# A change to a kernel

A Trainium2 kernel in raw Bass. Each change is traced through the code before it is run; then its result is given, and at the end why.

## The inputs

From the reference program:

~~~python
kernel_name = 'mk_vit_tower_d1_tok_img1024_r4_d2c3ae'
~~~

The reference program's inputs, by name, type and shape:

~~~text
x: float32 [16, 3, 96, 96]
L0_tok_W1: float32 [768, 256]
L0_tok_b1: float32 [256]
L0_tok_W2: float32 [256, 256]
L0_tok_b2: float32 [256]
L0_attn_w_norm_in: float32 [256]
L0_attn_w_norm_out: float32 [256]
L0_attn_router_w1: float32 [256, 128]
L0_attn_router_w2: float32 [128, 3]
L0_attn_router_b2: float32 [3]
L0_attn_ttt_w1: float32 [256, 64]
L0_attn_ttt_b1: float32 [64]
L0_attn_ttt_w2: float32 [64, 32]
L0_attn_ttt_b2: float32 [32]
L0_attn_lambdas: float32 [8]
L0_attn_slr_wq1: float32 [256, 32]
L0_attn_slr_wq2: float32 [256, 32]
L0_attn_slr_wk1: float32 [256, 32]
L0_attn_slr_wk2: float32 [256, 32]
L0_attn_slr_wv: float32 [256, 32]
L0_attn_slr_wo: float32 [32, 256]
L0_attn_slr_lam: float32 []
L0_attn_landmarks: float32 [64, 256]
L0_attn_mix_w: float32 [512, 256]
L0_attn_bus_compress: float32 [256, 128]
L0_attn_bus_expand: float32 [128, 256]
L0_attn_bus_publish: float32 [128, 128]
L0_ffn_W_fc: float32 [1024, 256]
L0_ffn_W_proj: float32 [256, 1024]
~~~

## The kernel

This version passes the check below. Parts that the changes do not touch are left out, as marked.

~~~python
from contextlib import ExitStack
import numpy as np
import concourse.bass as bass
from concourse import mybir
ALU = mybir.AluOpType
ACT = mybir.ActivationFunctionType
F32 = mybir.dt.float32
F32R = mybir.dt.float32r
AX = mybir.AxisListType
P = 128
D = 256
DF = D // P
B = 16
GRID = 6
S = GRID * GRID
T = B * S
# ... lines 17 to 21 left out
F = 1024
MF = F // P
# ... lines 24 to 29 left out
BETA, THRESHOLD, NUM_STEPS = 0.9, 1.0, 5
QUAD = 32
DX = D + 2
G_IMAGES = (10, 6)
G_TILES = (3, 2)
G_FIRST = (0, G_IMAGES[0])
G_TOKENS = tuple(n * S for n in G_IMAGES)
G_AT = (0, G_TOKENS[0])
NG = len(G_IMAGES)
NB = max(G_IMAGES)
NT = sum(G_TILES)
GT = max(G_TOKENS)
TILES = [(g, G_AT[g] + j * (G_TOKENS[g] // G_TILES[g]), G_TOKENS[g] // G_TILES[g])
         for g in range(NG) for j in range(G_TILES[g])]
# ... lines 44 to 49 stand in the diff
PACK_A = B2_AT + D
VEC = 3 * DF + 3 + 1
QK_AT = 0
V_AT = QK_AT + DF * P
R1_AT = V_AT + DF * DH
LW_AT = R1_AT + DF * P
R2_AT = LW_AT + DF * (SLOTS + DH)
WO_AT = R2_AT + 3
PACK_B = WO_AT + D
BUS_AT = 2 * DF * D
PACK_C = BUS_AT + D + BUS + D
def group_span(g):
    return slice(G_AT[g], G_AT[g] + G_TOKENS[g])
def spike_thresholds():
    f = np.float32
    def count(y):
        mem, spikes = f(0), 0
        for _ in range(NUM_STEPS):
            reset = f(mem - f(THRESHOLD) > 0)
            mem = f(f(f(BETA) * mem) + y) - reset * f(THRESHOLD)
            spikes += int(mem - f(THRESHOLD) > 0)
        return spikes
    steps = []
    for n in range(1, NUM_STEPS + 1):
# ... lines 74 to 82 left out
def build(nc, v_d, pw0_d, pw1_d, a_d, b_d, c_d, f_d, p_d, out_d):
    thresholds = spike_thresholds()
    ctx = ExitStack()
    with ctx:
# ... lines 87 to 90 left out
        W0 = D + G_TOKENS[0]
# ... lines 92 to 97 left out
        def patches_of(x, k, g):
            at = k * W0 + D if g == 0 else KP * W0 + k * G_TOKENS[1]
            return x[:, at:at + G_TOKENS[g]]
        hid_hi = pw_hi[:, 0:MF * T].rearrange("p (m n) -> p m n", m=MF)
        hid_lo = pw_lo[:, 0:MF * T].rearrange("p (m n) -> p m n", m=MF)
# ... lines 103 to 106 left out
        wf = pw[:, 0:DF * F]
        wp = pw[:, DF * F:DF * F + MF * D]
        wf_hi, wf_lo = sb("wf_hi", [P, DF * F], F32R), sb("wf_lo", [P, DF * F], F32R)
        wp_hi, wp_lo = sb("wp_hi", [P, MF * D], F32R), sb("wp_lo", [P, MF * D], F32R)
# ... lines 111 to 119 left out
        w_out = wb[:, WO_AT:PACK_B]
# ... lines 121 to 147 left out
        out2 = sb("out2", [P, NT, D])
# ... lines 149 to 153 left out
        Q_AT = [G_AT[g] + g * (HALF - S) for g in range(NG)]
        qs = sb("qs", [2 * DH, T + NG * (HALF - S)])
# ... lines 156 to 177 left out
        arc_m = sb("arc_m", [NB, NG])
        arc_b = sb("arc_b", [NB, NG])
        arc_e = sb("arc_e", [NB, NG, SLOTS])
        arc_s = sb("arc_s", [NB, NG])
        arc_r = sb("arc_r", [NB, NG])
        arc_p = sb("arc_p", [NB, NG, SLOTS])
# ... lines 184 to 188 left out
        rr = sb("rr", [P, NT])
        rms = sb("rms", [P, NT, D])
# ... lines 191 to 196 left out
        theta = sb("theta", [P, NUM_STEPS])
        thr = sb("thr", [P, G_TILES[0], NUM_STEPS])
        ve2 = sb("ve2", [P, NT])
        rs2 = sb("rs2", [P, NT])
        cent, yhat = rms, out2
        f_hi, f_lo = sb("f_hi", [P, DF, T], F32R), sb("f_lo", [P, DF, T], F32R)
        relu = sb("relu", [P, NBUF, GT])
        square = sb("square", [P, NBUF, GT])
        count, result = xhat, a
        image_row_f = relu[0:QUAD, 0, :]
        bank = [ctx.enter_context(nc.psum_tensor(f"bank{i}", [P, 512], F32)) for i in range(8)]
        def ps_z(g, m):
            return bank[2 * g + m][:, 0:G_TOKENS[g]]
# ... lines 210 to 217 left out
        ps_qk = [bank[0][:, 0:n] for n in G_TOKENS]
# ... lines 219 to 230 left out
        def ps_lg(g):
            return bank[5][:, B:4 * B].rearrange("p (j b) -> p j b", j=3)[:, :, images_of(g)]
        def ps_arc(g):
            return bank[4][0:G_IMAGES[g], 0:SLOTS]
        def ps_arct(g):
            return bank[4][0:SLOTS, SLOTS:SLOTS + G_IMAGES[g]]
        PT = [[(0, PAIRS_OF[0][0:3]), (1, PAIRS_OF[0][3:])], [(1, PAIRS_OF[1])]]
        def ps_pt(b, n):
            return bank[b][0:PAIR, 0:n * P].rearrange("p (j q) -> p j q", j=n)
# ... lines 240 to 249 stand in the diff
            b_, at = O_AT[t]
            return bank[b_][:, at:at + D]
        def ps_x(t):
            return bank[X_BANKS[t]][:, 0:DX]
        def ps_m(g, f):
            return bank[BUS_BANKS[g]][:, M_AT + f * NB:M_AT + f * NB + G_IMAGES[g]]
        def ps_row(g):
            return bank[BUS_BANKS[g]][:, ROW_AT:ROW_AT + DX]
        def ps_yt(t):
            return bank[YT_BANKS[t]][:, 0:D].rearrange("p (f n) -> p f n", f=DF)
        def ps_f(i):
            return bank[FC_BANKS[i % len(FC_BANKS)]][:, 0:G_TOKENS[i // MF]]
        def ps_y(i):
            t, _, cols, b_ = Y_PARTS[i]
            return bank[b_][0:TILES[t][2], 0:cols]
        names = """v_in warm_ready out2_ready row_ready row_taken a_in b_in c_in f_in p_in const_zero
        const_ready pad_ready lam_ready mixs_ready rw2b_ready w1lo_ready pwhi_ready pwlo_ready
        wfhi_ready wflo_ready wphi_ready wplo_ready z_ready hidden_ready h_ready h0_ready
# ... lines 268 to 271 left out
        sh_ready se_ready ssum_ready srec_ready sfac_ready neg_ready sp_ready probs_ready pt_ready
        pt_taken c_ready c_taken arc_ready arcm_ready arcb_ready arce_ready arcr_ready arcp_ready
        arct_ready arc_taken ssm_ready o_ready ssq_ready rve_ready rr_ready rms_ready h1p_ready
        m_ready mean_ready x_ready h1_ready stats2_ready mv2_ready ve2_ready rs2_ready yhat_ready
        yt_ready fhi_ready flo_ready fc_ready relu_ready square_ready hidhi_ready hidlo_pool
        hidlo_dve y_ready count_ready result_ready out_sem w1first_in w1first_hi row_zero row_base esum_ready emean_ready
        expand_ready theta_ready buslo_ready meanhi_ready rowlo_ready nm1_ready cent_ready msum_ready var2_ready
        thr_ready om_ready vet_ready""".split()
        s = {n: sem(n) for n in names}
        pw0_in = [sem(f"pw0_in{k}") for k in range(KP)]
# ... lines 282 to 289 stand in the diff
            sp_.dma_start(pw[:, 0:D], pw0_d[:, 0:D]).then_inc(s["w1first_in"], 16)
            for k in range(1, KP):
                sp_.dma_start(pw[:, k * W0:(k + 1) * W0], pw0_d[:, k * W0:(k + 1) * W0]).then_inc(pw0_in[k], 16)
            n = K1 * G_TOKENS[1]
            for h in range(2):
                sp_.dma_start(pw[:, G1 + h * n:G1 + (h + 1) * n], pw1_d[:, h * n:(h + 1) * n]).then_inc(pw1_in[h], 16)
                if h == 0:
                    sp_.dma_start(wa[:, :], a_d).then_inc(s["a_in"], 16)
            sp_.dma_start(wb[:, :], b_d).then_inc(s["b_in"], 16)
# ... lines 299 to 301 left out
            sp_.dma_start(wf[:, :], f_d).then_inc(s["f_in"], 16)
            sp_.dma_start(wp[:, :], p_d).then_inc(s["p_in"], 16)
            for i, (t, c0, cols, _) in enumerate(Y_PARTS[:-1]):
# ... lines 305 to 307 left out
            t, c0, cols, _ = Y_PARTS[-1]
            _, t0, n = TILES[t]
            half = cols // 2
            sp_.wait_ge(s["result_ready"], len(Y_PARTS))
            sp_.dma_start(out_d[t0:t0 + n, c0:c0 + half], result[0:n, t, c0:c0 + half]).then_inc(s["out_sem"], 16)
            sp_.wait_ge(s["out_sem"], 16 * (len(Y_PARTS) + 1))
        @block.gpsimd
        def _(pool):
# ... lines 316 to 327 left out
            for g in range(NG):
                at = Q_AT[g] + G_TOKENS[g]
# ... lines 330 to 333 left out
            for g in range(NG):
                t_, n_ = TILES_OF[g][0], TILES[TILES_OF[g][0]][2]
                part = image_sum[:, t_:t_ + G_TILES[g], :]
                g_.affine_select(out=part, in_=part, compare_op=ALU.is_ge, fill=0.0, base=G_AT[g],
                                 pattern=[[n_, G_TILES[g]], [-S, B]],
                                 channel_multiplier=1).then_inc(s["const_zero"], 1)
            pool.wait_ge(s["const_zero"], 4)
            for g in range(NG):
                t_, n_ = TILES_OF[g][0], TILES[TILES_OF[g][0]][2]
                part = image_sum[:, t_:t_ + G_TILES[g], :]
                g_.affine_select(out=part, in_=part, compare_op=ALU.is_ge, fill=0.0, base=S - 1 - G_AT[g],
                                 pattern=[[-n_, G_TILES[g]], [S, B]],
# ... lines 346 to 360 left out
            g_.tensor_scalar(one_minus_lam[:, :], lam, -1.0, 1.0, ALU.mult, ALU.add).then_inc(s["lam_ready"], 1)
# ... lines 362 to 370 left out
            g_.tensor_scalar(emean[:, :], esum[:, :], -1.0 / D, None, ALU.mult).then_inc(s["emean_ready"], 1)
            for j in range(NUM_STEPS):
# ... lines 373 to 377 left out
            def rms_power(t):
                n = TILES[t][2]
                pool.wait_ge(s["rve_ready"], t + 1)
                g_.tensor_tensor(rr[0:n, t:t + 1], rve[0:n, t:t + 1], minus_half[0:n, 0:1],
                                 ALU.pow).then_inc(s["rr_ready"], 1)
            def add_residual(t):
                n = TILES[t][2]
                pool.wait_ge(s["out2_ready"], t + 1)
                g_.tensor_scalar(om[0:n, t:t + 1], osum[0:n, t:t + 1], -1.0 / D, None,
                                 ALU.mult).then_inc(s["om_ready"], 1)
                g_.tensor_tensor(h1p[0:n, t, :], out2[0:n, t, :], h0[0:n, t, :], ALU.add).then_inc(s["h1p_ready"], 1)
# ... lines 389 to 391 left out
            def ln2_power(t):
                n = TILES[t][2]
                pool.wait_ge(s["ve2_ready"], t - G_TILES[0] + 1)
                g_.tensor_tensor(rs2[0:n, t:t + 1], ve2[0:n, t:t + 1], minus_half[0:n, 0:1],
                                 ALU.pow).then_inc(s["rs2_ready"], 1)
            def scaled_thresholds(t):
                n = TILES[t][2]
                pool.wait_ge(s["var2_ready"], t + 1)
                g_.tensor_scalar(ve2[0:n, t:t + 1], var2[0:n, t:t + 1], EPS_LN, None, ALU.add).then_inc(s["vet_ready"], 1)
# ... lines 401 to 414 stand in the diff
                pool.wait_ge(s["hidhi_ready"], i + 1)
                g_.tensor_tensor(hid_lo[:, m, group_span(g)], square[:, i % NBUF, 0:G_TOKENS[g]],
                                 hid_hi[:, m, group_span(g)].bitcast(F32),
                                 ALU.subtract).then_inc(s["hidlo_pool"], 1)
            for t in TILES_OF[0]:
                ln_power(t)
            for t in TILES_OF[1]:
                ln_power(t)
            wf_low(0)
            wf_low(1)
# ... lines 425 to 453 stand in the diff
            e = nc.scalar
            act.dma_start(pw[:, D:W0], pw0_d[:, D:W0]).then_inc(pw0_in[0], 16)
            act.dma_start(vec[:, :], v_d).then_inc(s["v_in"], 16)
            act.wait_ge(s["warm_ready"], 2)
            e.activation(loaded[:, 0:1], loaded[:, 1:2], ACT.Silu)
            for k in range(KP):
                at = slice(k * W0 + (D if k == 0 else 0), (k + 1) * W0)
                act.wait_ge(pw0_in[k], 16)
                e.activation(pw_hi[:, at], pw[:, at], ACT.Copy).then_inc(s["pwhi_ready"], 1)
            def patches_high(h):
                n1 = K1 * G_TOKENS[1]
# ... lines 465 to 467 left out
            def silu(g):
                for m in range(DF):
                    act.wait_ge(s["z_ready"], g * DF + m + 1)
                    e.activation(hidden[:, m, group_span(g)], ps_z(g, m), ACT.Silu,
# ... lines 472 to 488 left out
            def take_q(g):
                act.wait_ge(s["qk_ready"], g + 1)
                e.activation(qs[:, Q_AT[g]:Q_AT[g] + G_TOKENS[g]], ps_qk[g][0:2 * DH, :], ACT.Copy,
# ... lines 492 to 497 left out
            def router_hidden(g):
                act.wait_ge(s["r_ready"], g + 1)
                e.activation(rexp[:, images_of(g)], ps_hid(g), ACT.Exp, scale=-1.0 / S).then_inc(s["rexp_ready"], 1)
# ... lines 501 to 507 left out
            def exp_arc(g):
                nb = G_IMAGES[g]
                act.wait_ge(s["arcb_ready"], g + 1)
                e.activation(arc_e[0:nb, g, :], ps_arc(g), ACT.Exp, bias=arc_b[0:nb, g:g + 1],
                             scale=float(D) ** -0.5, accum_out=arc_s[0:nb, g:g + 1]).then_inc(s["arce_ready"], 1)
# ... lines 513 to 518 left out
            def squares(t):
# ... lines 520 to 523 left out
                e.activation(sqj[0:n, :], ps_o(t)[0:n, :], ACT.Square, scale=float(D) ** -0.5,
                             accum_out=ssq[0:n, t:t + 1]).then_inc(s["ssq_ready"], 1)
            def take_row(g):
                act.wait_ge(s["row_ready"], g + 1)
                e.activation(row[0:HALF, :], ps_row(g)[0:HALF, :], ACT.Copy).then_inc(s["row_taken"], 1)
# ... lines 529 to 539 left out
                e.activation(sqj[0:n, :], cent[0:n, t, :], ACT.Square, scale=float(D) ** -0.5,
                             accum_out=var2[0:n, t:t + 1]).then_inc(s["var2_ready"], 1)
            def take_k(g):
                act.wait_ge(s["qk_ready"], g + 1)
                e.activation(ks[:, group_span(g)], ps_qk[g][2 * DH:4 * DH, :], ACT.Copy).then_inc(s["k_taken"], 1)
            def bus_high(f):
                act.wait_ge(s["bus_ready"], f + 1)
                e.activation(bus_hi[:, f, :], ps_bus(f), ACT.Copy).then_inc(s["bus_taken"], 1)
            def f_high(t):
# ... lines 549 to 554 stand in the diff
            def relu_of(i):
                g = i // MF
                act.wait_ge(s["fc_ready"], i + 1)
                if i >= NBUF:
                    act.wait_ge(s["square_ready"], i - NBUF + 1)
                e.activation(relu[:, i % NBUF, 0:G_TOKENS[g]], ps_f(i), ACT.Relu).then_inc(s["relu_ready"], 1)
            def hid_high(i):
                g, m = divmod(i, MF)
                act.wait_ge(s["relu_ready"], i + 1)
                e.activation(hid_hi[:, m, group_span(g)], relu[:, i % NBUF, 0:G_TOKENS[g]],
# ... lines 565 to 592 left out
            e.activation(pub_exp[:, :], ps_pe, ACT.Copy).then_inc(s["pe_taken"], 1)
            take_q(0)
            e.activation(loaded[:, 0:1], loaded[:, 1:2], ACT.Exp)
            router_hidden(0)
            act.wait_ge(s["row_zero"], 3)
            for q in range(P // QUAD):
                e.activation(image_row[q * QUAD:(q + 1) * QUAD, :], image_row_f, ACT.Copy).then_inc(s["row_base"], 1)
            exps(0)
            normed(3)
# ... lines 602 to 621 stand in the diff
            take_q(1)
            take_k(1)
# ... lines 624 to 647 stand in the diff
                    squares(4)
            for t in TILES_OF[0]:
                variance(t)
            take_row(1)
            for t in TILES_OF[0]:
                make_h1(t)
            variance(3)
            variance(4)
            make_h1(3)
# ... lines 657 to 659 left out
            for i in range(MF, NG * MF):
                relu_of(i)
                hid_high(i)
            t, c0, cols, _ = Y_PARTS[-1]
            _, t0, n = TILES[t]
            act.wait_ge(s["result_ready"], len(Y_PARTS) + 1)
# ... lines 666 to 668 left out
        def _(pe):
# ... lines 670 to 674 left out
            def keep_warm(b_, n):
                for _ in range(n):
                    mm(bank[b_][:, :], warm[:, 0:P], warm[:, :], start=True, stop=True)
            def tokenizer_up(g, ks):
                def high_high(k):
# ... lines 680 to 683 left out
                    elif k % K1 == 0:
# ... lines 685 to 687 left out
                def high_low(k):
                    if g == 0:
                        pe.wait_ge(s["pwlo_ready"], k + 1)
                    elif k % K1 == 0:
# ... lines 692 to 727 left out
            def queries_keys(g):
                pe.wait_ge(s["xt_act"], TILES_OF[g][-1] + 1)
                pe.wait_ge(s["xt_dve"], G_TILES[0])
                if g >= 1:
                    pe.wait_ge(s["pt_taken"], 1)
                for k in range(DF):
                    last = mm(ps_qk[g], wqk[:, k, :], xT[:, k, group_span(g)],
# ... lines 735 to 767 left out
            def arc_logits(g):
                if g >= 1:
                    pe.wait_ge(s["arc_taken"], g)
                for k in range(DF):
                    last = mm(ps_arc(g), xT[:, k, G_AT[g] + S - 1:G_AT[g] + G_TOKENS[g]:S], lmwo[:, k, 0:SLOTS],
# ... lines 773 to 778 left out
            def transpose_probs(g):
                pe.wait_ge(s["probs_ready"], 2 * (g + 1))
# ... lines 781 to 794 left out
            def mixer(g, part, tiles=None):
# ... lines 796 to 798 left out
                for t in tiles or TILES_OF[g]:
                    _, t0, n = TILES[t]
                    for k in range(DF):
                        left, right = (xT, mix[:, DF + k, :]) if part == 0 else (ssm, mix_ssm[:, k, :])
                        mm(ps_o(t)[0:n, :], left[:, k, t0:t0 + n], right,
                           start=(part == 0 and k == 0 and O_AT[t][1] == 0), stop=False,
                           skip_group_check=True)
            def mixer_end(g):
                pe.wait_ge(s["c_taken"], g + 1)
                pe.wait_ge(s["arc_taken"], g + 1)
                for t in TILES_OF[g]:
                    _, t0, n = TILES[t]
                    last = mm(ps_o(t)[0:n, :], comb[:, t0:t0 + n], lmwo_mix[:, :],
# ... lines 812 to 814 left out
            def image_means(g, tiles=None):
                for t in tiles or TILES_OF[g]:
                    pe.wait_ge(s["out2_ready"], t + 1)
                    for f in range(DF):
                        n = TILES[t][2]
                        last = mm(ps_m(g, f), out2[0:n, t, f * P:(f + 1) * P],
                                  image_sum[0:n, t, G_FIRST[g]:G_FIRST[g] + G_IMAGES[g]],
                                  start=(t == TILES_OF[g][0] and f == 0), stop=(t == TILES_OF[g][-1]),
                                  skip_group_check=True)
                if t == TILES_OF[g][-1]:
                    last.then_inc(s["m_ready"], 1)
            def bus_rows(g):
                pe.wait_ge(s["mean_ready"], g + 1)
                pe.wait_ge(s["buslo_ready"], DF)
                for k in range(DF):
                    mm(ps_row(g), mean[:, k, :], bus_lo[:, k, :], start=(k == 0), stop=False)
                    last = mm(ps_row(g), mean[:, k, :], bus_hi[:, k, :], start=False, stop=(k == DF - 1))
                last.then_inc(s["row_ready"], 1)
# ... lines 833 to 841 left out
            def transpose_y(t):
                n = TILES[t][2]
                if t in TILES_OF[0]:
                    pe.wait_ge(s["cent_ready"], t + 1)
                else:
                    pe.wait_ge(s["yhat_ready"], t - G_TILES[0] + 1)
                source = cent if t in TILES_OF[0] else yhat
                transposes(lambda f: ps_yt(t)[:, f, :], source[:, t, :], n).then_inc(s["yt_ready"], 1)
            def mlp_up(i):
                g, m = divmod(i, MF)
                if m == 0:
# ... lines 853 to 860 stand in the diff
                    mm(ps_f(i), wf_hi[:, at], f_hi[:, k, group_span(g)], start=False, stop=False)
                if m == 0:
                    pe.wait_ge(s["flo_ready"], TILES_OF[g][-1] + 1)
                for k in range(DF):
                    at = slice(k * F + m * P, k * F + (m + 1) * P)
                    last = mm(ps_f(i), wf_hi[:, at], f_lo[:, k, group_span(g)], start=False, stop=(k == DF - 1))
                last.then_inc(s["fc_ready"], 1)
            def mlp_down(i, ms=range(MF)):
                t, c0, cols, _ = Y_PARTS[i]
                g, t0, n = TILES[t]
                if ms[0] == 0 and i == 2:
                    pe.wait_ge(s["msum_ready"], 4)
                elif ms[0] == 0 and i >= 4:
                    pe.wait_ge(s["result_ready"], i - 3)
# ... lines 875 to 882 stand in the diff
                        pe.wait_ge(s["wplo_ready"], m * D // WC + 1)
                    at = slice(m * D + c0, m * D + c0 + cols)
                    last = mm_split(ps_y(i), (hid_hi[:, m, t0:t0 + n], hid_lo[:, m, t0:t0 + n]),
                                    (wp_hi[:, at], wp_lo[:, at]), start=(m == 0), stop=(m == MF - 1))
                if ms[-1] == MF - 1:
                    last.then_inc(s["y_ready"], 1)
            pe.wait_ge(s["warm_ready"], 1)
            keep_warm(7, WARM)
# ... lines 891 to 905 left out
            pe.wait_ge(s["h0_ready"], G_TILES[0])
# ... lines 907 to 913 left out
            pe.wait_ge(s["pad_ready"], 2 + NG)
# ... lines 915 to 935 left out
            arc_transpose(0)
            mixer(0, 1, [1])
            router_up(1)
            mixer(0, 1, [2])
            mixer_end(0)
            router_logits(1)
            queries_keys(1)
            arc_logits(1)
# ... lines 944 to 957 stand in the diff
            pe.wait_ge(s["arce_ready"], NG)
# ... lines 959 to 975 stand in the diff
            mlp_down(0, range(4, MF))
            bus_rows(1)
            mlp_down(1, range(3))
            bus_spread(1)
            mlp_down(1, range(3, MF))
            mlp_down(2, range(2))
            transpose_y(3)
            mlp_down(2, range(2, 3))
            transpose_y(4)
            mlp_down(2, range(3, MF))
            for i in range(MF, 2 * MF):
# ... lines 987 to 990 left out
        def _(dve):
# ... lines 992 to 999 left out
            n1 = K1 * G_TOKENS[1]
# ... lines 1001 to 1005 left out
            def h0_add(t):
                n = TILES[t][2]
                dve.wait_ge(s["h_ready"], t + 1)
                v.tensor_tensor(h0[0:n, t, :], ps_h(t)[0:n, :], b2[0:n, :], ALU.add).then_inc(s["h0_ready"], 1)
# ... lines 1010 to 1017 left out
            def h0_var(t):
                n = TILES[t][2]
                dve.wait_ge(s["mv_ready"], t + 1)
                v.scalar_tensor_tensor(ve[0:n, t, :], var_scale[0:n, :], mv[0:n, t, 1:2], var_shift[0:n, :],
                                       ALU.mult, ALU.add).then_inc(s["ve_ready"], 1)
            def neg_mean(t):
                n = TILES[t][2]
                dve.wait_ge(s["rs_ready"], t + 1)
                v.tensor_scalar(nm[0:n, t, :], rs[0:n, t, :], mv[0:n, t, 0:1], -1.0,
                                ALU.mult, ALU.mult).then_inc(s["nm_ready"], 1)
            def take_xt(t):
                _, t0, n = TILES[t]
                dve.wait_ge(s["xt_ready"], t + 1)
                v.tensor_scalar(xT[:, 1, t0:t0 + n], ps_xt(t, 1)[:, 0:n], w_in[:, 1:2], None,
                                ALU.mult).then_inc(s["xt_dve"], 1)
            def take_k(g):
                dve.wait_ge(s["qk_ready"], g + 1)
                v.tensor_copy(ks[:, group_span(g)], ps_qk[g][2 * DH:4 * DH, :]).then_inc(s["k_taken"], 1)
            def route_of(g):
                for f in range(DF):
                    last = v.tensor_reduce(route[:, f, images_of(g)],
                                           xT[:, f, group_span(g)].rearrange("p (b s) -> p b s", s=S),
                                           AX.X, ALU.add)
# ... lines 1041 to 1052 left out
            def scan(g, f):
                v.tensor_tensor_scan(ssm[:, f, group_span(g)], lam_scan[:, f, 0:G_TOKENS[g]],
                                     xT[:, f, group_span(g)], 0.0, ALU.mult, ALU.add).then_inc(s["ssm_ready"], 1)
            def probs_factors(g):
                j0, n = PAIRS_OF[g][0], len(PAIRS_OF[g])
                dve.wait_ge(s["se_ready"], g + 1)
                v.tensor_reduce(ssum[:, :, j0:j0 + n], se[:, :, j0:j0 + n, :], AX.X, ALU.add).then_inc(s["ssum_ready"], 1)
                dve.wait_ge(s["ssum_ready"], g + 1)
                v.reciprocal(srec[:, :, j0:j0 + n], ssum[:, :, j0:j0 + n]).then_inc(s["srec_ready"], 1)
                dve.wait_ge(s["srec_ready"], g + 1)
                v.tensor_scalar(sfac[:, j0:j0 + n], srec[:, 1, j0:j0 + n], neg_lam[:, :], None,
                                ALU.mult).then_inc(s["sfac_ready"], 1)
            def make_probs(g):
                j0, n = PAIRS_OF[g][0], len(PAIRS_OF[g])
                v.tensor_tensor(sp[:, 0, j0:j0 + n, :], se[:, 0, j0:j0 + n, :],
                                srec[:, 0, j0:j0 + n].unsqueeze(2).to_broadcast([P, n, S]),
                                ALU.mult).then_inc(s["sp_ready"], 1)
                dve.wait_ge(s["sfac_ready"], g + 1)
                v.tensor_tensor(sp[:, 1, j0:j0 + n, :], se[:, 1, j0:j0 + n, :],
                                sfac[:, j0:j0 + n].unsqueeze(2).to_broadcast([P, n, S]),
                                ALU.mult).then_inc(s["sp_ready"], 1)
                dve.wait_ge(s["sp_ready"], 2 * (g + 1))
                for r in range(2):
                    rows = slice(r * HALF, (r + 1) * HALF)
                    v.tensor_tensor(probs[rows, j0:j0 + n, r * S:(r + 1) * S], sp[rows, 0, j0:j0 + n, :],
                                    sp[rows, 1, j0:j0 + n, :], ALU.add).then_inc(s["probs_ready"], 1)
            def router_hidden(g):
                js = images_of(g)
                dve.wait_ge(s["rexp_ready"], g + 1)
                v.tensor_scalar(rden[:, js], rexp[:, js], 1.0, None, ALU.add).then_inc(s["rden_ready"], 1)
                dve.wait_ge(s["rden_ready"], g + 1)
                v.reciprocal(rrec[:, js], rden[:, js]).then_inc(s["rrec_ready"], 1)
                dve.wait_ge(s["rrec_ready"], g + 1)
                v.scalar_tensor_tensor(rhid[:, js], ps_hid(g), 1.0 / S, rrec[:, js],
                                       ALU.mult, ALU.mult).then_inc(s["rhid_ready"], 1)
            def router_shift(g):
                js, nb = images_of(g), G_IMAGES[g]
                dve.wait_ge(s["lg_ready"], g + 1)
                v.tensor_tensor(lg[:, js, :], ps_lg(g).rearrange("p j b -> p b j"),
                                rb2.unsqueeze(1).to_broadcast([P, nb, 3]), ALU.add).then_inc(s["lg_added"], 1)
# ... lines 1093 to 1097 left out
            def router_gates(g):
                js = images_of(g)
                dve.wait_ge(s["lg_exp"], g + 1)
                v.tensor_reduce(lgs[:, js], lge[:, js, :], AX.X, ALU.add).then_inc(s["lg_sum"], 1)
                v.tensor_tensor(gsum[:, js], lge[:, js, 1], lge[:, js, 2], ALU.add).then_inc(s["lg_gsum"], 1)
                dve.wait_ge(s["lg_sum"], g + 1)
                v.reciprocal(lgr[:, js], lgs[:, js]).then_inc(s["lg_rec"], 1)
                dve.wait_ge(s["lg_rec"], g + 1)
                dve.wait_ge(s["lg_gsum"], g + 1)
                v.tensor_tensor(gate[:, js], gsum[:, js], lgr[:, js], ALU.mult).then_inc(s["gate_ready"], 1)
                v.tensor_tensor(p_full[:, js], lge[:, js, 2], lgr[:, js], ALU.mult).then_inc(s["pfull_ready"], 1)
            def arc_shift(g):
# ... lines 1110 to 1113 left out
                v.tensor_scalar(arc_b[0:nb, g:g + 1], arc_m[0:nb, g:g + 1], -float(D) ** -0.5, None,
                                ALU.mult).then_inc(s["arcb_ready"], 1)
            def arc_probs(g):
# ... lines 1117 to 1120 left out
                v.tensor_scalar(arc_p[0:nb, g, :], arc_e[0:nb, g, :], arc_r[0:nb, g:g + 1], None,
                                ALU.mult).then_inc(s["arcp_ready"], 1)
            def gated_arc(g):
                dve.wait_ge(s["arct_ready"], g + 1)
                dve.wait_ge(s["pfull_ready"], g + 1)
                v.tensor_tensor(comb[0:SLOTS, G_AT[g] + S - 1:G_AT[g] + G_TOKENS[g]:S], ps_arct(g),
                                p_full[0:SLOTS, images_of(g)], ALU.mult).then_inc(s["arc_taken"], 1)
            def gated_context(g):
# ... lines 1129 to 1131 left out
                v.tensor_tensor(comb[SLOTS:SLOTS + DH, group_span(g)].rearrange("p (b s) -> p b s", s=S),
                                ps_c(g).rearrange("p (b s) -> p b s", s=S),
                                gate[SLOTS:SLOTS + DH, b0:b0 + nb].unsqueeze(2).to_broadcast([DH, nb, S]),
                                ALU.mult).then_inc(s["c_taken"], 1)
            def rms_arg(t):
                n = TILES[t][2]
                dve.wait_ge(s["ssq_ready"], t + 1)
                v.tensor_scalar(rve[0:n, t:t + 1], ssq[0:n, t:t + 1], EPS_RMS, None,
                                ALU.add).then_inc(s["rve_ready"], 1)
# ... lines 1141 to 1153 stand in the diff
                sums = bank[BUS_BANKS[g]][:, M_AT:M_AT + DF * NB].rearrange("p (f b) -> p f b", f=DF)[:, :, 0:nb]
                dve.wait_ge(s["m_ready"], g + 1)
                v.tensor_scalar(mean[:, :, 0:nb], sums, 0.1 / S, None, ALU.mult).then_inc(s["meanhi_ready"], 1)
                dve.wait_ge(s["meanhi_ready"], g + 1)
                v.scalar_tensor_tensor(mean[:, :, QUAD:QUAD + nb], sums, 0.1 / S, mean[:, :, 0:nb].bitcast(F32),
                                       ALU.mult, ALU.subtract).then_inc(s["mean_ready"], 1)
            def bus_low(f):
                dve.wait_ge(s["bus_taken"], f + 1)
                v.tensor_tensor(bus_lo[:, f, :], ps_bus(f), bus_hi[:, f, :].bitcast(F32),
                                ALU.subtract).then_inc(s["buslo_ready"], 1)
# ... lines 1164 to 1167 left out
            def centered(t):
# ... lines 1169 to 1172 left out
                v.scalar_tensor_tensor(cent[0:n, t, :], ps_x(t)[0:n, 0:D], nm1[0:n, t:t + 1], h1p[0:n, t, :],
                                       ALU.add, ALU.add).then_inc(s["cent_ready"], 1)
# ... lines 1175 to 1179 left out
            def h1_var(t):
                n = TILES[t][2]
                dve.wait_ge(s["var2_ready"], t + 1)
                v.tensor_scalar(ve2[0:n, t:t + 1], var2[0:n, t:t + 1], EPS_LN, None, ALU.add).then_inc(s["ve2_ready"], 1)
            def make_yhat(t):
                n = TILES[t][2]
                dve.wait_ge(s["rs2_ready"], t - G_TILES[0] + 1)
                v.tensor_scalar(yhat[0:n, t, :], cent[0:n, t, :], rs2[0:n, t:t + 1], None,
                                ALU.mult).then_inc(s["yhat_ready"], 1)
            def f_low(t):
                _, t0, n = TILES[t]
                dve.wait_ge(s["fhi_ready"], t + 1)
                v.tensor_tensor(f_lo[:, :, t0:t0 + n], ps_yt(t)[:, :, 0:n], f_hi[:, :, t0:t0 + n].bitcast(F32),
                                ALU.subtract).then_inc(s["flo_ready"], 1)
# ... lines 1194 to 1211 stand in the diff
                n = TILES[t][2]
                count_, h1_, result_ = (x[0:n, t, c0:c0 + cols] for x in (count, h1, result))
                over = thr[0:n, t, j:j + 1] if t in TILES_OF[0] and j < NUM_STEPS else thresholds[min(j, NUM_STEPS - 1)]
                if j == 0:
                    dve.wait_ge(s["y_ready"], i + 1)
                    dve.wait_ge(s["thr_ready"], min(t + 1, G_TILES[0]))
                    v.tensor_scalar(count_, ps_y(i), over, None,
                                    ALU.is_gt).then_inc(s["count_ready"], 1)
                elif j < NUM_STEPS:
                    dve.wait_ge(s["count_ready"], NUM_STEPS * i + j)
                    v.scalar_tensor_tensor(count_, ps_y(i), over, count_,
                                           ALU.is_gt, ALU.add).then_inc(s["count_ready"], 1)
                else:
                    dve.wait_ge(s["h1_ready"], t + 1)
                    dve.wait_ge(s["count_ready"], NUM_STEPS * (i + 1))
                    v.scalar_tensor_tensor(result_, count_, 1.0 / NUM_STEPS, h1_,
                                           ALU.mult, ALU.add).then_inc(s["result_ready"], 1)
            def spikes(i, first=0, end=NUM_STEPS + 1):
                for j in range(first, end):
                    spike_step(i, j)
            def last_spikes(i):
                t, c0, cols, _ = Y_PARTS[i]
                n, half = TILES[t][2], cols // 2
                done = NUM_STEPS * i
                for j in range(NUM_STEPS + 1):
                    for h in range(2):
# ... lines 1238 to 1246 left out
                        elif j < NUM_STEPS:
                            dve.wait_ge(s["count_ready"], done + 2 * (j - 1) + h + 1)
                            v.scalar_tensor_tensor(count_, y_, thresholds[j], count_,
                                                   ALU.is_gt, ALU.add).then_inc(s["count_ready"], 1)
                        else:
                            dve.wait_ge(s["count_ready"], done + 2 * (j - 1) + h + 1)
                            v.scalar_tensor_tensor(result[0:n, t, at], count_, 1.0 / NUM_STEPS,
                                                   h1[0:n, t, at], ALU.mult, ALU.add).then_inc(s["result_ready"], 1)
            dve.wait_ge(s["v_in"], 16)
            v.tensor_scalar(neg_lam[:, :], slr_lam, -1.0, None, ALU.mult).then_inc(s["neg_ready"], 1)
# ... lines 1257 to 1271 left out
            dve.wait_ge(s["xt_act"], G_TILES[0])
            dve.wait_ge(s["xt_dve"], G_TILES[0])
# ... lines 1274 to 1280 left out
            router_hidden(0)
# ... lines 1282 to 1288 left out
            h0_moments(4)
            h0_var(4)
            probs_factors(0)
            neg_mean(4)
            dve.wait_ge(s["pad_ready"], 2 + NG)
            make_probs(0)
            router_shift(0)
            arc_shift(0)
            router_gates(0)
# ... lines 1298 to 1310 stand in the diff
            mixer_out(0)
            rms_arg(2)
            mixer_out(1)
            mixer_add(0)
            mixer_out(2)
            mixer_add(1)
# ... lines 1317 to 1354 stand in the diff
            centered(3)
            centered(4)
            token_mean(3)
            token_mean(4)
            h1_var(3)
            spikes(0, 2, 3)
            h1_var(4)
            make_yhat(3)
# ... lines 1363 to 1376 stand in the diff
                spike_step(t, j)
            spikes(3)
            last_spikes(4)
def lay_out(i):
    def chunks(w):
        w = np.asarray(w)
        return w.reshape(w.shape[0] // P, P, w.shape[1]).transpose(1, 0, 2)
    def flat(w):
# ... lines 1385 to 1393 left out
    arrays = {
        "vectors": np.concatenate([*cols, lam, rows(i["L0_attn_router_b2"], 3),
                                   rows(i["L0_attn_slr_lam"], 1)], axis=1),
        "patches0_w1": np.concatenate([chunks(i["L0_tok_W1"]), chunks(x)[:, :, 0:G_TOKENS[0]]], axis=2).reshape(P, -1),
        "patches1": chunks(x)[:, :, G_TOKENS[0]:].reshape(P, -1),
# ... lines 1399 to 1418 left out
~~~

## The check

Each version is built for the chip and then run in the instruction-level simulator with its race detector on. The run must end, and the outputs must be finite and agree with the reference within bounds. A version can fail by a data race, a semaphore race, a deadlock, NaN or inf, wrong values, a read of memory that it has not written, or a refusal by the build. The simulator fills memory that was never written with NaN and refuses most reads of bytes that still belong to an earlier tile.

## Change 1, to the kernel above

~~~diff
--- before.py
+++ after.py
@@ -44,6 +44,8 @@
 TILES_OF = [[t for t, tile in enumerate(TILES) if tile[0] == g] for g in range(NG)]
 PAIRS_OF = [range(G_FIRST[g] // 2, (G_FIRST[g] + G_IMAGES[g]) // 2) for g in range(NG)]
 NBUF = 3
+WF_ORDER = (0, 2, 1, 3)
+LOW_BY_DVE = (2, 5, 7, 8, 11, 14)
 WARM = 8
 WC = 512
 W2_AT, B2_AT = 0, DF * D
@@ -240,10 +242,10 @@
         def ps_c(g):
             return bank[(4, 5)[g]][SLOTS:SLOTS + DH, 0:G_TOKENS[g]]
         O_AT = [(2, 0), (2, D), (3, 0), (0, 0), (0, D)]
-        Y_PARTS = [(0, 0, D, 4), (1, 0, D, 5), (2, 0, D, 0), (3, 0, D, 7), (4, 0, D, 4)]
+        Y_PARTS = [(0, 0, D, 4), (1, 0, D, 5), (2, 0, D, 0), (3, 0, D, 1), (4, 0, D, 4)]
         X_BANKS = [2, 6, 3, 0, 7]
         YT_BANKS = [7, 4, 5, 1, 2]
-        FC_BANKS = [6, 2, 3]
+        FC_BANKS = [6, 2, 3, 7]
         BUS_BANKS = [5, 1]
         M_AT, ROW_AT = 64, P
         def ps_o(t):
@@ -282,8 +284,10 @@
         pw1_in = [sem(f"pw1_in{h}") for h in range(2)]
         K1 = KP // 2
         G1 = KP * W0
+        def by_dve(n):
+            return sum(i < n for i in LOW_BY_DVE)
         def by_pool(n):
-            return n - n // 3
+            return n - by_dve(n)
         block = ctx.enter_context(nc.Block())
         @block.sync
         def _(sp_):
@@ -401,14 +405,14 @@
                 pool.wait_ge(s["vet_ready"], t + 1)
                 g_.tensor_scalar(thr[0:n, t, :], theta[0:n, :], ve2[0:n, t:t + 1], None,
                                  ALU.mult).then_inc(s["thr_ready"], 1)
-            def low_part(w, hi, lo, c, hi_ready, lo_ready):
-                pool.wait_ge(hi_ready, c + 1)
+            def low_part(w, hi, lo, c, n, hi_ready, lo_ready):
+                pool.wait_ge(hi_ready, n + 1)
                 at = slice(c * WC, (c + 1) * WC)
                 g_.tensor_tensor(lo[:, at], w[:, at], hi[:, at].bitcast(F32), ALU.subtract).then_inc(lo_ready, 1)
-            def wf_low(c):
-                low_part(wf, wf_hi, wf_lo, c, s["wfhi_ready"], s["wflo_ready"])
+            def wf_low(n):
+                low_part(wf, wf_hi, wf_lo, WF_ORDER[n], n, s["wfhi_ready"], s["wflo_ready"])
             def wp_low(c):
-                low_part(wp, wp_hi, wp_lo, c, s["wphi_ready"], s["wplo_ready"])
+                low_part(wp, wp_hi, wp_lo, c, c, s["wphi_ready"], s["wplo_ready"])
             def hid_low(i):
                 g, m = divmod(i, MF)
                 pool.wait_ge(s["square_ready"], i + 1)
@@ -425,29 +429,30 @@
             wf_low(2)
             for t in TILES_OF[0]:
                 rms_power(t)
-            pool.wait_ge(s["out2_ready"], G_TILES[0])
             wf_low(3)
             for t in TILES_OF[0]:
                 add_residual(t)
-            for c in range(4):
-                wp_low(c)
+            wp_low(0)
+            wp_low(1)
+            wp_low(2)
+            pool.wait_ge(s["probs_ready"], 2 * NG)
             hid_low(0)
+            wp_low(3)
             hid_low(1)
             hid_low(3)
+            hid_low(4)
             rms_power(3)
             rms_power(4)
-            hid_low(4)
             hid_low(6)
             add_residual(3)
             add_residual(4)
-            hid_low(7)
             pool.wait_ge(s["theta_ready"], NUM_STEPS)
             for t in TILES_OF[0]:
                 scaled_thresholds(t)
             for t in TILES_OF[1]:
                 ln2_power(t)
             for i in range(MF, NG * MF):
-                if i % 3 != 2:
+                if i not in LOW_BY_DVE:
                     hid_low(i)
         @block.scalar
         def _(act):
@@ -549,6 +554,8 @@
                 _, t0, n = TILES[t]
                 act.wait_ge(s["yt_ready"], t + 1)
                 e.activation(f_hi[:, :, t0:t0 + n], ps_yt(t)[:, :, 0:n], ACT.Copy).then_inc(s["fhi_ready"], 1)
+            def wf_high(n):
+                high_part(wf, wf_hi, WF_ORDER[n], s["wfhi_ready"])
             def high_part(w, hi, c, ready):
                 at = slice(c * WC, (c + 1) * WC)
                 e.activation(hi[:, at], w[:, at], ACT.Copy).then_inc(ready, 1)
@@ -602,20 +609,20 @@
             take_v(0)
             take_xt(3)
             normed(4)
+            bus_high(0)
+            bus_high(1)
             take_xt(4)
             exp_router(0)
             exp_arc(0)
             take_probs(0, 0, 0)
             take_probs(1, 0, 1)
             act.wait_ge(s["f_in"], 16)
-            high_part(wf, wf_hi, 0, s["wfhi_ready"])
-            bus_high(0)
-            bus_high(1)
-            high_part(wf, wf_hi, 1, s["wfhi_ready"])
-            high_part(wf, wf_hi, 2, s["wfhi_ready"])
+            wf_high(0)
+            wf_high(1)
+            wf_high(2)
             router_hidden(1)
             layernorm(0)
-            high_part(wf, wf_hi, 3, s["wfhi_ready"])
+            wf_high(3)
             squares(0)
             squares(1)
             squares(2)
@@ -624,24 +631,24 @@
             layernorm(1)
             layernorm(2)
             exp_router(1)
+            exp_arc(1)
             act.wait_ge(s["p_in"], 16)
             high_part(wp, wp_hi, 0, s["wphi_ready"])
-            exp_arc(1)
+            take_row(0)
             exps(1)
-            take_row(0)
             take_v(1)
             high_part(wp, wp_hi, 1, s["wphi_ready"])
-            high_part(wp, wp_hi, 2, s["wphi_ready"])
             f_high(0)
             f_high(1)
             f_high(2)
-            high_part(wp, wp_hi, 3, s["wphi_ready"])
+            high_part(wp, wp_hi, 2, s["wphi_ready"])
             layernorm(3)
             layernorm(4)
+            high_part(wp, wp_hi, 3, s["wphi_ready"])
             for i in range(MF):
                 relu_of(i)
                 hid_high(i)
-                if i == 1:
+                if i == 2:
                     take_probs(2, 1, 0)
                 if i == 4:
                     squares(3)
@@ -853,8 +860,13 @@
                     pe.wait_ge(s["fhi_ready"], TILES_OF[g][-1] + 1)
                 if m == 0 and g == 0:
                     pe.wait_ge(s["msum_ready"], G_TILES[0])
-                if i >= len(FC_BANKS):
-                    pe.wait_ge(s["square_ready"], i - len(FC_BANKS) + 1)
+                before = i - len(FC_BANKS)
+                if before in LOW_BY_DVE:
+                    pe.wait_ge(s["hidlo_dve"], by_dve(before + 1))
+                elif before >= 0:
+                    pe.wait_ge(s["square_ready"], before + 1)
+                if g == 0 and m % (MF // 2) == 0:
+                    pe.wait_ge(s["wflo_ready"], 2 + 2 * (m // (MF // 2)))
                 for k in range(DF):
                     at = slice(k * F + m * P, k * F + (m + 1) * P)
                     mm(ps_f(i), wf_lo[:, at], f_hi[:, k, group_span(g)], start=(k == 0), stop=False)
@@ -875,8 +887,8 @@
                 for m in ms:
                     if t == TILES_OF[g][0]:
                         j = MF * g + m
-                        if j % 3 == 2:
-                            pe.wait_ge(s["hidlo_dve"], (j + 1) // 3)
+                        if j in LOW_BY_DVE:
+                            pe.wait_ge(s["hidlo_dve"], by_dve(j + 1))
                         else:
                             pe.wait_ge(s["hidlo_pool"], by_pool(j + 1))
                     if m * D % WC == 0 and t == 0:
@@ -944,14 +956,11 @@
             scores(1)
             mixer(1, 0, [3])
             pe.wait_ge(s["lg_added"], NG)
-            image_means(0, [0, 1])
+            image_means(0)
             mixer(1, 0, [4])
-            image_means(0, [2])
+            bus_rows(0)
             values(1)
-            keep_warm(3, 1)
-            bus_rows(0)
             mixer(1, 1, [3])
-            keep_warm(3, 1)
             pe.wait_ge(s["sh_ready"], 2)
             bus_spread(0)
             mixer(1, 1, [4])
@@ -959,17 +968,16 @@
             for t in TILES_OF[0]:
                 transpose_y(t)
             pe.wait_ge(s["v_taken"], NG)
-            keep_warm(1, 4)
-            pe.wait_ge(s["wflo_ready"], DF * F // WC)
+            keep_warm(1, 3)
             for i in range(MF):
                 mlp_up(i)
-                if i == 0:
+                if i == 1:
                     arc_transpose(1)
-                if i == 1:
+                if i == 2:
                     transpose_probs(1)
-                if i == 2:
+                if i == 3:
                     context(1)
-                if i == 3:
+                if i == 4:
                     mixer_end(1)
             mlp_down(0, range(4))
             image_means(1)
@@ -1141,13 +1149,13 @@
             def mixer_out(t):
                 n = TILES[t][2]
                 dve.wait_ge(s["rr_ready"], t + 1)
-                v.scalar_tensor_tensor(rms[0:n, t, :], ps_o(t)[0:n, :], rr[0:n, t:t + 1], w_out[0:n, :],
+                v.scalar_tensor_tensor(ps_o(t)[0:n, :], ps_o(t)[0:n, :], rr[0:n, t:t + 1], w_out[0:n, :],
                                        ALU.mult, ALU.mult).then_inc(s["rms_ready"], 1)
             def mixer_add(t):
                 n = TILES[t][2]
                 dve.wait_ge(s["rms_ready"], t + 1)
                 dve.wait_ge(s["a_ready"], t + 1)
-                v.scalar_tensor_tensor(out2[0:n, t, :], rms[0:n, t, :], 1.0, a[0:n, t, :], ALU.mult, ALU.add,
+                v.scalar_tensor_tensor(out2[0:n, t, :], ps_o(t)[0:n, :], 1.0, a[0:n, t, :], ALU.mult, ALU.add,
                                        accum_out=osum[0:n, t:t + 1]).then_inc(s["out2_ready"], 1)
             def take_mean(g):
                 nb = G_IMAGES[g]
@@ -1194,18 +1202,18 @@
             def square_of(i):
                 g = i // MF
                 dve.wait_ge(s["relu_ready"], i + 1)
-                if i >= NBUF and (i - NBUF) % 3 != 2:
-                    dve.wait_ge(s["hidlo_pool"], by_pool(i - NBUF + 1))
-                elif i >= NBUF:
-                    dve.wait_ge(s["hidlo_dve"], (i - NBUF + 1) // 3)
-                v.tensor_tensor(square[:, i % NBUF, 0:G_TOKENS[g]], ps_f(i),
-                                relu[:, i % NBUF, 0:G_TOKENS[g]], ALU.mult).then_inc(s["square_ready"], 1)
+                before = i - NBUF
+                if before in LOW_BY_DVE:
+                    dve.wait_ge(s["hidlo_dve"], by_dve(before + 1))
+                elif before >= 0:
+                    dve.wait_ge(s["hidlo_pool"], by_pool(before + 1))
+                to = ps_f(i) if i in LOW_BY_DVE else square[:, i % NBUF, 0:G_TOKENS[g]]
+                v.tensor_tensor(to, ps_f(i), relu[:, i % NBUF, 0:G_TOKENS[g]], ALU.mult).then_inc(s["square_ready"], 1)
             def hid_low(i):
                 g, m = divmod(i, MF)
                 dve.wait_ge(s["square_ready"], i + 1)
                 dve.wait_ge(s["hidhi_ready"], i + 1)
-                v.tensor_tensor(hid_lo[:, m, group_span(g)], square[:, i % NBUF, 0:G_TOKENS[g]],
-                                hid_hi[:, m, group_span(g)].bitcast(F32),
+                v.tensor_tensor(hid_lo[:, m, group_span(g)], ps_f(i), hid_hi[:, m, group_span(g)].bitcast(F32),
                                 ALU.subtract).then_inc(s["hidlo_dve"], 1)
             def spike_step(i, j):
                 t, c0, cols, _ = Y_PARTS[i]
@@ -1298,13 +1306,13 @@
             dve.wait_ge(s["xt_act"], NT)
             route_of(1)
             arc_probs(0)
+            bus_low(0)
+            bus_low(1)
             gated_context(0)
             gated_arc(0)
             scan(1, 0)
+            router_hidden(1)
             scan(1, 1)
-            router_hidden(1)
-            bus_low(0)
-            bus_low(1)
             dve.wait_ge(s["b_in"], 16)
             rms_arg(0)
             rms_arg(1)
@@ -1317,38 +1325,39 @@
             router_shift(1)
             mixer_add(2)
             arc_shift(1)
+            take_mean(0)
             shift_scores(1)
-            take_mean(0)
-            probs_factors(1)
             row_low(0)
-            router_gates(1)
             for t in TILES_OF[0]:
                 centered(t)
+            f_low(0)
+            f_low(1)
             for t in TILES_OF[0]:
                 token_mean(t)
+            f_low(2)
+            router_gates(1)
             arc_probs(1)
-            f_low(0)
-            f_low(1)
-            f_low(2)
+            probs_factors(1)
             make_probs(1)
             square_of(0)
             gated_arc(1)
             square_of(1)
             square_of(2)
             hid_low(2)
+            square_of(3)
             gated_context(1)
-            square_of(3)
             square_of(4)
+            square_of(5)
+            hid_low(5)
             rms_arg(3)
             rms_arg(4)
-            square_of(5)
+            square_of(6)
             mixer_out(3)
             mixer_out(4)
             mixer_add(3)
             mixer_add(4)
-            square_of(6)
-            hid_low(5)
             square_of(7)
+            hid_low(7)
             take_mean(1)
             row_low(1)
             spikes(0, 0, 2)
@@ -1363,14 +1372,15 @@
             spikes(0, 3, 4)
             make_yhat(4)
             spikes(0, 4)
+            spikes(1, 0, 1)
             f_low(3)
             f_low(4)
-            spikes(1)
-            later = [(2, j) for j in range(NUM_STEPS + 1)]
+            spikes(1, 1, 4)
+            later = [(1, j) for j in range(4, NUM_STEPS + 1)] + [(2, j) for j in range(NUM_STEPS + 1)]
             for i in range(MF, NG * MF):
                 square_of(i)
-                if i > MF and i % 3 == 0:
-                    hid_low(i - 1)
+                if i in LOW_BY_DVE:
+                    hid_low(i)
                 elif later:
                     spike_step(*later.pop(0))
             for t, j in later:
~~~

### Trace

**Step 1. Hunks in order.**
- Constants: `WF_ORDER = (0, 2, 1, 3)`, `LOW_BY_DVE = (2, 5, 7, 8, 11, 14)`.
- Banks: `Y_PARTS[3]` goes from bank 7 to 1; `FC_BANKS` gains bank 7.
- `by_dve` and `by_pool` count through the list.
- Pool: `low_part` takes `n`; `out2_ready` wait removed; `probs_ready` wait added; `hid_low(7)` dropped; `wp_low` and `rms_power` reordered.
- ACT: `wf_high`; `bus_high` earlier; `exp_arc(1)`, `take_row(0)` and wp parts moved; `take_probs(2, 1, 0)` at i=2.
- PE: bank-reuse waits, split `wflo_ready` wait, `mlp_down` waits, `bus_rows(0)` moved, warm matmuls removed, group-1 insertions one trip later.
- DVE: `mixer_out` writes PSUM in place; `square_of` writes `ps_f(i)` for listed i; `hid_low` reads `ps_f(i)`; many reorderings.

**Step 2. Counts.** Pool issues `hid_low` for 0, 1, 3, 4, 6, then 9, 10, 12, 13, 15. DVE issues 2, 5, 7, then 8, 11, 14. `by_pool(1)`=1, `by_pool(5)`=4, `by_pool(7)`=5, `by_pool(11)`=11-4=7 and `by_pool(16)`=10, each matching its place. `by_dve(3)`=1, `by_dve(8)`=3, `by_dve(9)`=4, `by_dve(15)`=6 match too. Each of `hidlo_pool` and `hidlo_dve` has a single incrementing engine.

**Step 3. Square slots.** Slot i%3 is reused. For i=10 the wait is `hidlo_dve`≥3 for 7, yet 7 never wrote slot 1; the last user is 4, read by Pool. Is that read covered? `square_of(7)` waits `hidlo_pool`≥`by_pool(5)`=4 although it writes PSUM, and it precedes 10 on the same queue. Covered. i=9 waits pool 5 (for 6), i=12 waits 6 (for 9), i=13 waits 7 (for 10), i=15 waits 8 (for 12). Slot 2 is never written: 2, 5, 8, 11, 14 are all listed.

**Step 4. Legality of in-place PSUM.** `v.tensor_tensor(to, ps_f(i), relu...)` has one PSUM input, an SBUF input and an fp32 PSUM output. `hid_low` reads `ps_f(i)` and SBUF `hid_hi`. `mixer_add` reads `ps_o(t)` and SBUF `a`. The Trainium skill's PSUM page allows VectorE one PSUM tensor input and 4-byte writes, so these are legal. Dependent reads wait on `square_ready` or `rms_ready`.

**Step 5. ps_f banks.** i maps to 6, 2, 3, 7 by i%4.
- mlp_up(3), bank 7: the former tenant is `ps_yt(0)`. `mlp_up(0)` waits `flo_ready`≥3, so `f_low(0)` has read it.
- mlp_up(6), before=2: `hidlo_dve`≥1. mlp_up(7), before=3: `square_ready`≥4. Pool does not read `ps_f`, so that is enough.
- `bus_spread(1)` writes `ps_x(4)` in bank 7, where `ps_f(7)` is now read by DVE `hid_low(7)`. The preceding `mlp_down(0, range(4, MF))` waits `hidlo_dve`≥3 at j=7. Ordered.
- `transpose_y(4)` writes bank 2 after i=5: the same wait covers 5.
- mlp_up(8), bank 6: `square_ready`≥5. mlp_up(9), bank 2, held `ps_yt(4)`: `mlp_up(8)` waits `flo_ready`≥5. mlp_up(11), bank 7, held `ps_x(4)`, consumed by `centered(4)` before `f_low(4)`.
- mlp_up(12): `hidlo_dve`≥4. mlp_up(15): ≥5.

**Step 6. Y bank 1.** `mlp_down(3)` has no wait of its own. Bank 1 last held `ps_yt(3)`, read by `f_high(3)` and `f_low(3)`. The visible loop over `range(MF, 2 * MF)` is followed by lines left out; after its `mlp_up(8)`, `flo_ready`≥5 protects the bank. `mlp_down(3)` needs group 1's hidden values, so it must stand after that.

**Step 7. mixer_out in place.** Tiles 0 and 1 share bank 2. Could ScalarE `squares(1)` read bank 2 during the write by `mixer_out(0)`? DVE runs `rms_arg(1)`, waiting `ssq_ready`≥2, first. `squares(2)` is in bank 3, and `rms_arg(2)` precedes `mixer_out(2)`. For 3 and 4 in bank 0, both `rms_arg` come first. Later PE writers of banks 2, 3 and 0: `bus_spread` follows means, hence `out2_ready`; the removed `keep_warm(3, 1)` cannot collide. The banks of scores are not printed; the `sh_ready` wait before `bus_spread(0)` suggests they are a bank reused there, and bank 2 or 3 would hold unread `ps_o`. That cannot be decided from the print.
`cent` aliases `rms`; `mixer_out` no longer touches it, which only removes hazards.

**Step 8. Weight order.** Chunk c covers k=c//2 and four m's. Order 0, 2 gives m=0..3 for both k; 1, 3 gives m=4..7. The waits are `2 + 2 * (m // 4)`: 2 at m=0, 4 at m=4, before the first `wf_lo` read. ACT and Pool both map n through `WF_ORDER`, and `wflo_ready` implies the high part. The arguments of `low_part` line up.

**Step 9. Deadlock around group 0.** Pool waits `probs_ready`≥4 before `hid_low(0)`. DVE `make_probs(1)` needs centered tiles, `f_low` and `exps(1)`; from Pool these need only `add_residual(0..2)`, issued earlier. `wp_low(2)` waits on ACT's part 2, now behind `f_high(2)`, which needs only cent and transposes. No cycle.
PE: up(0), up(1), arc_transpose, up(2), transpose_probs, up(3), context, up(4), mixer_end. DVE `gated_arc(1)` before `square_of(1)` needs only up(1). ACT's `take_probs` at i=2 needs the transposes after up(2). `square_of(3)` needs up(3), which has no reuse wait. `gated_context(1)` needs context after up(3). up(4) needs `square_ready`≥1. `squares(3)` and `squares(4)` at i=4 need mixer_end, whose `c_taken` comes before `square_of(4)`. Pool `rms_power(3)` follows `hid_low(4)` and needs `rms_arg(3)`, reached after `hid_low(5)`; `square_of(6)` needs pool 3. All advance.

**Step 10. Row path.** `take_mean(0)` needs `m_ready`, behind `lg_added`≥2 (from `router_shift(1)`, earlier on DVE) and `out2_ready`≥3. `bus_rows(0)` needs `mean_ready` and `buslo_ready`; ACT `take_row(0)` precedes `exps(1)` and does not need it. PE's `sh_ready`≥2 needs `shift_scores(1)`, after `take_mean(0)`. Fine.

**Step 11. bus_high moved ahead of take_xt(4).** It waits `bus_ready`; PE's producer is in lines left out. Were it placed after work needing `take_xt(4)` or `take_probs`, ACT would stall for ever. Undecidable here; `pub_exp` is taken well before.

**Step 12. Tail.** `spikes(1, 0, 1)` follows `spikes(0, 4)`, so counts 5 then 6 hold. `later` has 8 entries; i=9, 10, 12, 13, 15 pop five and the last loop runs three. `result_ready` order is 0, 1, 2. `f_low(3)` does not need spikes of part 1, and `y_ready`≥2 is posted before `transpose_y(3)`.

**Step 13. Weighing.** No printed line gives a fault. The riskiest new access is `hid_low(7)` reading bank 7 ahead of `ps_x(4)`, closed by `pe.wait_ge(s["hidlo_dve"], by_dve(j + 1))`. The remaining doubt is the hidden PE position of the bus product and the scores bank. The forecast is a pass.

Verdict before the run: it passes the check (chance of passing: 82 in 100).

### Result

The version passed the check. It also gave the right result on a Trainium2 chip.

## Why change 1 passed

A near version failed with a data race:

~~~text
PsumBankConflict: PSUM bank conflict (core 0): Activation READ(bank7) and the earlier PE WRITE(bank7) both use PSUM bank 7, partitions 0-31, and nothing orders them: the earlier instruction is PE instruction #422 and engine Activation is only synchronized with PE instructions through #418.
Prior Instruction I-1078 :  PE Matmult wait:S[hidlo_pool]>=6 out=[dt.float32@bank7_set:[[512, 108], [1, 256]]] in=[dt.float32r@wp_lo_set+256:[[2048, 128], [1, 256]], dt.float32r@pw_hi_set+936:[[4992, 128], [1, 108]]] start_tensor_calc=False stop_tensor_calc=False tile_size=(128, 128) tile_position=(0, 0) 
[cut]
~~~

From that version to this one:

~~~diff
--- before.py
+++ after.py
@@ -243,5 +243,5 @@
             return bank[(4, 5)[g]][SLOTS:SLOTS + DH, 0:G_TOKENS[g]]
         O_AT = [(2, 0), (2, D), (3, 0), (0, 0), (0, D)]
-        Y_PARTS = [(0, 0, D, 4), (1, 0, D, 5), (2, 0, D, 0), (3, 0, D, 7), (4, 0, D, 4)]
+        Y_PARTS = [(0, 0, D, 4), (1, 0, D, 5), (2, 0, D, 0), (3, 0, D, 1), (4, 0, D, 4)]
         X_BANKS = [2, 6, 3, 0, 7]
         YT_BANKS = [7, 4, 5, 1, 2]
~~~

The change adds bank 7 to the rotation: `FC_BANKS = [6, 2, 3, 7]`. In group 1, `ps_f(11)` and `ps_f(15)` therefore lie in bank 7. The first kernel also kept `Y_PARTS[3]` in bank 7, which was safe while `FC_BANKS` was `[6, 2, 3]`.

The near version kept that part there. Its message shows PE writing 256 columns of bank 7 with `wp_lo_set+256` and `pw_hi_set+936`. With m=1 and tile 3 these are 1·256 and 576+360, so the write is the m=1 step of `mlp_down(3)`. Its wait `hidlo_pool>=6` equals `by_pool(10)`.

The unordered ACT read is likely `relu_of(15)`; the message does not name it. `fc_ready` orders ACT behind the up-projection only, not behind a later down-projection matmul. The PSUM page states the rule: two engines must not use one bank and quadrant at once, whatever the columns.

Here `(3, 0, D, 1)` puts the sum in bank 1, which no `ps_f` uses. Its earlier tenant `ps_yt(3)` is finished, since `mlp_up(8)` waits `flo_ready` at 5 and the m=0 step, the first to write the bank, needs hidden tile 8. Another bank-7 hand-over, `ps_x(4)` after `ps_f(7)`, is held by the `hidlo_dve` wait at j=7. The chip run was also right.

The trace in hindsight. The forecast was right. Step 6 decided it, but only partly: it cleared the past tenant of bank 1 and did not say that bank 7 would have clashed with `ps_f(15)`.

Step 6 is false in "`mlp_down(3)` has no wait of its own": tile 3 is the first of group 1, so it waits at every m, for instance `hidlo_dve` at 4 for j=8 and `hidlo_pool` at 6 for j=9.

Steps 6, 7 and 11 rested on left-out lines: the PE interleaving, the scores banks and the `bus_ready` producer. The pass settles the doubts of steps 7 and 11 for the simulator, and the right chip result shows no harm there.

To carry over. When a bank joins a rotating PSUM list, check every other tenant of that bank whose life overlaps the rotation, including accumulators that PE interleaves with it, because the semaphore for a rotating tile does not cover a later matmul into that bank.
